# Moving the slot-table loads of the layer-0 build-and-sum phase from the GpSimd queue to the ScalarE queue

A Trainium2 kernel in raw Bass, reviewed for correctness before it was run.

## The reference

~~~python
import numpy as np
import jax
import jax.numpy as jnp
def _softmax(x, axis=-1):
    return jax.nn.softmax(x, axis=axis)
def _gelu(x):
    return jax.nn.gelu(x, approximate=True)
def _silu(x):
    return jax.nn.silu(x)
def _sigmoid(x):
    return jax.nn.sigmoid(x)
def _layernorm(x, axis=-1, eps=1e-05):
    m = jnp.mean(x, axis=axis, keepdims=True)
    v = jnp.var(x, axis=axis, keepdims=True)
    return (x - m) / jnp.sqrt(v + eps)
def _scatter_add(tgt, idx, src, axis=0):
    return tgt.at[idx].add(src)
def _segment_sum(src, seg, n):
    return jax.ops.segment_sum(src, seg, n)
kernel_name = 'mk_gnn_preln_d2_gnn_r8_7bb3ac'
def setup_inputs(seed: int=0):
    np.random.seed(seed)
    _w = jnp.asarray
    def _rec_inputs():
        import jax
        import jax.numpy as jnp
        _gk = jax.random.key(seed)
        x = -0.000202 + 1 * jax.random.normal(jax.random.fold_in(_gk, 1), (6250, 64), jnp.float32)
        src = jax.random.randint(jax.random.fold_in(_gk, 2), (200000,), 0, 6250, jnp.int32)
        dst = jax.random.randint(jax.random.fold_in(_gk, 3), (200000,), 0, 6250, jnp.int32)
        _o = jnp.argsort(dst, stable=True)
        src = src[_o]
        dst = dst[_o]
        return (x, src, dst)
    x, src, dst = _rec_inputs()
    def _L0_gnn_setup():
        import jax, jax.numpy as jnp
        import numpy as np
        key = jax.random.key(seed)
        k1, k2, k3 = jax.random.split(key, 3)
        N, E, D = (12500, 156250, 64)
        feat = jax.random.normal(k1, (N, D), dtype=jnp.float32)
        src = jax.random.randint(k2, (E,), 0, N, dtype=jnp.int32)
        dst = jax.random.randint(k3, (E,), 0, N, dtype=jnp.int32)
        return {'feat': feat, 'src': src, 'dst': dst, 'n_nodes': N}
    _L0_gnn_all = _L0_gnn_setup()
    _L0_gnn_in = {k: v for k, v in _L0_gnn_all.items() if k in ()}
    del _L0_gnn_all
    def _L1_gnn_setup():
        import jax, jax.numpy as jnp
        import numpy as np
        N_NODES = 12500
        N_EDGES = 150000
        HID = 64
        N_LAYERS = 3
        GAMMA = -0.45
        ZETA = 1.05
        key = jax.random.key(seed)
        ks = jax.random.split(key, 8)
        s = 0.05
        return {'features': jax.random.normal(ks[0], (N_NODES, HID), jnp.float32), 'nb_W': jax.random.normal(ks[1], (N_LAYERS, HID, HID), jnp.float32) * s, 'nb_b': jnp.zeros((N_LAYERS, HID), jnp.float32), 'self_W': jax.random.normal(ks[2], (N_LAYERS, HID, HID), jnp.float32) * s, 'self_b': jnp.zeros((N_LAYERS, HID), jnp.float32), 'att1_W': jax.random.normal(ks[3], (N_LAYERS, 2 * HID, HID), jnp.float32) * s, 'att1_b': jnp.zeros((N_LAYERS, HID), jnp.float32), 'att2_W': jax.random.normal(ks[4], (N_LAYERS, HID, 1), jnp.float32) * s, 'att2_b': jnp.zeros((N_LAYERS, 1), jnp.float32), 'row': jax.random.randint(ks[5], (N_EDGES,), 0, N_NODES, jnp.int32), 'col': jax.random.randint(ks[6], (N_EDGES,), 0, N_NODES, jnp.int32)}
    _L1_gnn_all = _L1_gnn_setup()
    _L1_gnn_in = {k: v for k, v in _L1_gnn_all.items() if k in ('nb_W', 'nb_b', 'self_W', 'self_b', 'att1_W', 'att1_b', 'att2_W', 'att2_b')}
    del _L1_gnn_all
    return {'x': x, 'src': src, 'dst': dst, 'L1_gnn_nb_W': _L1_gnn_in['nb_W'], 'L1_gnn_nb_b': _L1_gnn_in['nb_b'], 'L1_gnn_self_W': _L1_gnn_in['self_W'], 'L1_gnn_self_b': _L1_gnn_in['self_b'], 'L1_gnn_att1_W': _L1_gnn_in['att1_W'], 'L1_gnn_att1_b': _L1_gnn_in['att1_b'], 'L1_gnn_att2_W': _L1_gnn_in['att2_W'], 'L1_gnn_att2_b': _L1_gnn_in['att2_b']}
def reference(x, src, dst, L1_gnn_nb_W, L1_gnn_nb_b, L1_gnn_self_W, L1_gnn_self_b, L1_gnn_att1_W, L1_gnn_att1_b, L1_gnn_att2_W, L1_gnn_att2_b):
    import jax
    import jax.numpy as jnp
    def _L0_gnn_ref(feat, src, dst, n_nodes):
        import jax, jax.numpy as jnp
        import numpy as np
        messages = feat[src]
        out = jax.ops.segment_sum(messages, dst, num_segments=n_nodes)
        return out
    def _L1_gnn_ref(features, nb_W, nb_b, self_W, self_b, att1_W, att1_b, att2_W, att2_b, row, col):
        import jax, jax.numpy as jnp
        import numpy as np
        N_NODES = 12500
        N_EDGES = 150000
        HID = 64
        N_LAYERS = 3
        GAMMA = -0.45
        ZETA = 1.05
        n = features.shape[0]
        x = features
        out = features
        for l in range(N_LAYERS):
            f1 = jax.nn.relu(x[row] @ nb_W[l] + nb_b[l])
            f2 = jax.nn.relu(x[col] @ self_W[l] + self_b[l])
            h = jax.nn.relu(jnp.concatenate([f1, f2], axis=1) @ att1_W[l] + att1_b[l])
            log_alpha = (h @ att2_W[l] + att2_b[l])[:, 0]
            mask = jnp.clip(jax.nn.sigmoid(log_alpha) * (ZETA - GAMMA) + GAMMA, 0.0, 1.0)
            rowsum = jax.ops.segment_sum(mask, row, num_segments=n) + 1e-06
            d_inv_sqrt = jnp.clip(rowsum ** (-0.5), 0.0, 10.0)
            vals = mask * d_inv_sqrt[row] * d_inv_sqrt[col]
            x = jax.ops.segment_sum(vals[:, None] * x[col], row, num_segments=n)
            out = out + x
        return out
    h = jnp.maximum(_layernorm(x, axis=-1), 0.0)
    x = x + _L0_gnn_ref(h, src, dst, 6250)
    h = jnp.maximum(_layernorm(x, axis=-1), 0.0)
    x = x + _L1_gnn_ref(h, L1_gnn_nb_W, L1_gnn_nb_b, L1_gnn_self_W, L1_gnn_self_b, L1_gnn_att1_W, L1_gnn_att1_b, L1_gnn_att2_W, L1_gnn_att2_b, src, dst)
    return x
_drawn_inputs = setup_inputs
def setup_inputs(seed=0):
    import zlib
    import numpy as np
    out = dict(_drawn_inputs(seed))
    spreads = {'L1_gnn_nb_b': (0.0, 0.8),
     'L1_gnn_self_b': (0.0, 0.8),
     'L1_gnn_att1_b': (0.0, 0.8),
     'L1_gnn_att2_b': (0.0, 0.8)}
    factors = {'L1_gnn_nb_W': 8.0, 'L1_gnn_self_W': 8.0, 'L1_gnn_att1_W': 8.0, 'L1_gnn_att2_W': 8.0}
    for name, (base, spread) in spreads.items():
        noise = np.random.default_rng([zlib.crc32(name.encode()), seed]).standard_normal(out[name].shape)
        drawn = base * np.exp(spread * noise) if base else spread * noise
        out[name] = jnp.asarray(drawn.astype(out[name].dtype))
    for name, factor in factors.items():
        out[name] = (out[name] * factor).astype(out[name].dtype)
    return out
~~~

## The kernel before

This version passed the check below.

Parts that the change does not touch are left out, as marked.

~~~python
import concourse.bass as bass
from concourse import mybir
from collections import namedtuple
from contextlib import ExitStack, contextmanager
F32 = mybir.dt.float32
BF16 = mybir.dt.bfloat16
FP8 = mybir.dt.float8e4
I32 = mybir.dt.int32
U8 = mybir.dt.uint8
ALU = mybir.AluOpType
ACT = mybir.ActivationFunctionType
X = mybir.AxisListType.X
P = 128
PARTS = 3
CH = 8
HOT = 56
COLS = 6
GROUPS = 6
WIN = COLS * GROUPS
BLOCK_KEY = 64
RANK0 = 8
GAMMA, ZETA = -0.45, 1.05
EPS_LN, EPS_SUM, D_MAX = 1e-5, 1e-6, 10.0
# ... lines 24 to 40 left out
def phase(nc, names, again=False):
    with ExitStack() as st:
        sems = {n: st.enter_context(nc.semaphore(n)) for n in names.split()}
# ... lines 44 to 64 left out
def make_plan(x, src, dst, nb_w, out, cap):
# ... lines 66 to 76 left out
    k.NBP = (k.NB // 4 + 1) * 4
    k.HALF = P // 2
    assert k.NT >= WIN and k.NB < BLOCK_KEY
    return k
def allocate(nc, k, st):
    def sb(name, shape, dt):
        return st.enter_context(nc.sbuf_tensor(name, shape, dt))
# ... lines 84 to 109 left out
    k.spill_sems = {n: st.enter_context(nc.semaphore("spill_" + n)) for n in names.split()}
def allocate_sort(nc, k, st):
    def sb(name, shape, dt):
        return st.enter_context(nc.sbuf_tensor(name, shape, dt))
# ... lines 114 to 122 left out
def constants(nc, k):
    with phase(nc, "iota_done made step") as (s, block):
        @block.gpsimd
        def _(pool):
            nc.gpsimd.iota(k.iota[:, :], [[1, P]], base=0, channel_multiplier=0,
                           allow_small_or_imprecise_dtypes=True).then_inc(s["iota_done"], 1)
            nc.gpsimd.iota(k.pcol[:, :], [[0, 1]], base=0, channel_multiplier=1,
                           allow_small_or_imprecise_dtypes=True).then_inc(s["iota_done"], 1)
        @block.vector
# ... lines 132 to 151 left out
def load_inputs(nc, k, src, dst, x):
    whole = k.N // P
    tiles = -(-k.NT // P)
    full = k.E // (P * P)
    chunks, last = divmod(k.E - full * P * P, P)
    n_loads = 2 * (1 + (chunks > 0) + (last > 0))
    with ExitStack() as st:
        def sb(name, shape, dt):
            return st.enter_context(nc.sbuf_tensor(name, shape, dt))
# ... lines 161 to 167 left out
        turn_ps = [[st.enter_context(nc.psum_tensor(f"end_ps{e}_{i}", [P, 4, P], F32)) for i in range(-(-tiles // 4))]
                   for e in range(2)]
        with phase(nc, "padded loaded rows_padded rows_loaded converted turned taken counted step") as (s, block):
            @block.sync
            def _(sp):
                sp.wait_ge(s["padded"], 2)
                for e, ends in enumerate((src, dst)):
                    sp.dma_start(raw[e][:, 0:full, :],
                                 ends[0:full * P * P].rearrange("(j q e) -> q j e", q=P, e=P)).then_inc(s["loaded"], 16)
                    if chunks:
                        at = full * P * P
                        sp.dma_start(raw[e][0:chunks, full, :],
                                     ends[at:at + chunks * P].rearrange("(q e) -> q e", e=P)).then_inc(s["loaded"], 16)
                    if last:
                        sp.dma_start(raw[e][chunks:chunks + 1, full, 0:last],
                                     ends[k.E - last:k.E].rearrange("(q e) -> q e", q=1)).then_inc(s["loaded"], 16)
                sp.wait_ge(s["rows_padded"], 1)
# ... lines 185 to 202 left out
            def _(dve):
# ... lines 204 to 215 left out
                nc.vector.tensor_reduce(sooner_n[:, :], sooner[:, :, :], X, ALU.add).then_inc(s["counted"], 1)
                for e, ends in enumerate((k.srci, k.dsti)):
                    dve.wait_ge(s["turned"], e + 1)
                    for i, t in enumerate(turn_ps[e]):
                        z = min(4 * P, k.NT - i * 4 * P)
                        move = nc.vector.tensor_copy(ends[:, i * 4 * P:i * 4 * P + z],
# ... lines 222 to 237 left out
def sort_edges(nc, k):
    NB, NBP, HALF = k.NB, k.NBP, k.HALF
    with ExitStack() as st:
        def sb(name, shape, dt):
            return st.enter_context(nc.sbuf_tensor(name, shape, dt))
        def ps(name, shape, dt=F32):
            return st.enter_context(nc.psum_tensor(name, shape, dt))
# ... lines 245 to 252 left out
        hot = sb("hot_w", [P, 2, COLS, GROUPS, NBP], BF16)
        value = sb("value_w", [P, 2, WIN, 2 * HALF], BF16)
        twin = sb("twin", [P, 2, COLS - 1, WIN], BF16)
        sooner = sb("sooner_w", [P, 2, GROUPS, NBP], BF16)
        picked = sb("picked_w", [P, COLS, GROUPS, NBP], BF16)
        folded = sb("folded_w", [P, WIN, NBP // 2], BF16)
        spread = sb("spread", [P, WIN, P], BF16)
        bins = sb("bins", [2 * HALF, 2, P], U8)
        sooner_ps = [ps(f"sooner_ps{i}", [P, GROUPS, NBP]) for i in range(2)]
        rank_ps = [ps(f"rank_ps{i}", [P, WIN]) for i in range(2)]
        bins_ps = [ps(f"bins_ps{i}", [2 * HALF, P]) for i in range(2)]
        by_column = hot[:, :, :, :, :].rearrange("p b a g n -> p b (a g) n")
        picked_cols = picked[:, :, :, :].rearrange("p a g n -> p (a g) n")
        with phase(nc, "passed keyed placed blocks_wide places_wide hot_ready twins_ready values_ready prefixed prefix_ready "
                       "picked folded ranked ranks_wide spread scattered bins_ready noted stored0 stored1 value_ready "
                       "root_ready step pool_step") as (s, block):
            stored = [s["stored0"], s["stored1"]]
            @block.gpsimd
            def _(pool):
                def fetch_key(c, b):
                    at = bass.ds(pool.value_load(k.starts[0:1, bass.ds(c, 1)]), WIN)
                    pool.tensor_tensor(local[:, b, :], k.key[:, at], k.bases[:, bass.ds(c, 1)].to_broadcast([P, WIN]),
                                       ALU.subtract).then_inc(s["keyed"], 1)
                def fetch_places(c, b):
                    at = bass.ds(pool.value_load(k.starts[0:1, bass.ds(c, 1)]), WIN)
                    pool.tensor_copy(place_w[:, b, :, :], k.place1[:, :, at]).then_inc(s["placed"], 1)
                def note_spills(c, b, step):
                    wait_count(pool, s, s["ranks_wide"], c + 3)
                    at = bass.ds(pool.value_load(k.starts[0:1, bass.ds(c, 1)]), WIN)
                    step(pool.tensor_scalar(off[:, :], rank_few[:, b, :], -(RANK0 + 0.5 * (k.CAP - 1)), None, ALU.add))
                    step(pool.tensor_tensor(off[:, :], off[:, :], off[:, :], ALU.mult))
# ... lines 284 to 395 left out
            def _(sp):
                for b in range(2):
                    sp.sem_inc(stored[b], 16)
                def row(c, b, nth, first):
                    wait_count(sp, s, s["bins_ready"], c + 3)
                    sp.dma_start(k.slots_dram[:, bass.ds(c, 1), :].rearrange("r c e -> r (c e)"), bins[:, b, :])\
                        .then_inc(stored[b], 16)
                each_row(sp, NB, row)
# ... lines 404 to 406 left out
            def _(dve):
# ... lines 408 to 422 left out
                def set_values(c, b):
                    dve.wait_ge(s["hot_ready"], c + 3)
                    dve.wait_ge(s["placed"], c + 3)
                    dve.wait_ge(s["scattered"], c + 1)
                    nc.vector.tensor_tensor(value[:, b, :, HALF:HALF + NBP], by_column[:, b, :, :],
                                            place_w[:, b, 1, :].unsqueeze(2).to_broadcast([P, WIN, NBP]), ALU.mult)
                    dve.wait_ge(s["places_wide"], c + 3)
# ... lines 430 to 496 left out
def count_spills(nc, k):
    spans = [(a, min(a + 512, k.NT)) for a in range(0, k.NT, 512)]
    with ExitStack() as st:
        col_ps = [st.enter_context(nc.psum_tensor(f"col_ps{i}", [P, 512], F32)) for i in range(len(spans))]
        all_f = st.enter_context(nc.sbuf_tensor("all_f", [1, len(spans)], F32))
        with phase(nc, "summed step") as (s, block):
            @block.tensor
            def _(pe):
                for i, (a, z) in enumerate(spans):
                    last = nc.tensor.matmul(col_ps[i][:, 0:z - a], k.ones[:, :], k.spill[:, a:z], start=True, stop=True)
                last.then_inc(s["summed"], 1)
            @block.vector
            def _(dve):
                step = Chain(dve, s["step"])
                dve.wait_ge(s["summed"], 1)
                for i, (a, z) in enumerate(spans):
                    dve.tensor_copy(k.col_spills[:, a:z], col_ps[i][0:1, 0:z - a])
                    last = dve.tensor_reduce(all_f[:, i:i + 1], col_ps[i][0:1, 0:z - a], X, ALU.add)
# ... lines 515 to 517 left out
def spilled_edges(nc, k, stored, gathers, by, acc, width, stage):
    NB, D = k.NB, k.D
# ... lines 520 to 522 left out
    with nc.If(spilled > 0):
        with spill_phase(nc, k) as (s, block):
            @block.sync
            def _(sp):
                for rows, table in stored:
                    sp.dma_start(table.rearrange("(b p) d -> p b d", p=P), rows).then_inc(s["spill_stored"], 16)
                sp.wait_ge(s["spill_stored"], 16 * len(stored))
            for engine in (block.gpsimd, block.tensor, block.scalar, block.vector):
                engine(idle)
        with nc.Fori(0, k.NT) as t:
            in_col = nc.values_load(k.col_spills[0:1, bass.ds(t, 1)], skip_runtime_bounds_check_because="only tested")
            with nc.If(in_col > 0):
                spilled_column(nc, k, t, gathers, by, acc, width, stage, group, n)
        nc.all_engine_barrier()
def spilled_column(nc, k, t, gathers, by, acc, width, stage, group, n):
    NB, D = k.NB, k.D
    with ExitStack() as st:
        def sb(name, shape, dt):
            return st.enter_context(nc.sbuf_tensor(name + "_" + stage, shape, dt))
# ... lines 542 to 549 left out
        total_ps = [st.enter_context(nc.psum_tensor(f"sp_ps{i}_{stage}", [P, group, width], F32)) for i in range(n)]
        with spill_phase(nc, k) as (s, block):
            block.sync(idle)
            @block.gpsimd
            def _(pool):
                pool.wait_ge(s["picked"], 1)
                for i, (table, _e) in enumerate(gathers):
                    pool.indirect_dma_start(out=row[:, i, :], out_offset=None, in_=table,
                                            in_offset=bass.IndirectOffsetOnAxis(ap=index[:, i:i + 1], axis=0),
                                            bounds_check=NB * P - 1, oob_is_err=False).then_inc(s["gathered_rows"], 16)
            @block.tensor
# ... lines 561 to 572 left out
            def _(dve):
                step = Chain(dve, s["step"])
                edge = bass.ds(t, 1)
                for i, (_t, end) in enumerate(gathers):
                    last = dve.tensor_single_scalar(index[:, i:i + 1], end[:, edge], NB * P - 1, ALU.min)
                last.then_inc(s["picked"], 1)
# ... lines 579 to 582 left out
                step(dve.tensor_scalar(block_hot[:, :], k.iota[:, 0:NB], ends_f[:, 0:1], k.spill[:, edge],
                                       ALU.is_equal, ALU.mult))
                dve.wait_ge(s["gathered_rows"], 16 * len(gathers))
                summed = 1
                if stage == "masks":
                    step(dve.tensor_tensor(row[:, 0, :], row[:, 0, :], row[:, 1, :], ALU.add))
                    step(dve.scalar_tensor_tensor(row[:, 0, :], row[:, 0, :], 0.0, k.w3[:, :], ALU.max, ALU.mult))
                    dve.tensor_reduce(logit[:, :], row[:, 0, :], X, ALU.add).then_inc(s["multiplied"], 1)
                    dve.wait_ge(s["multiplied"], 2)
                    step(dve.tensor_scalar(logit[:, :], logit[:, :], ZETA - GAMMA, GAMMA, ALU.mult, ALU.add))
                    step(dve.tensor_scalar(logit[:, :], logit[:, :], 0.0, 1.0, ALU.max, ALU.min))
                    dve.tensor_copy(k.spill_mask[:, edge], logit[:, :])
                    step(dve.tensor_scalar(spread[:, :, 0], block_hot[:, :], logit[:, 0:1], None, ALU.mult))
                    summed = 3
                else:
                    if stage == "messages":
                        step(dve.tensor_tensor(block_hot[:, :], block_hot[:, :],
                                               k.spill_mask[:, edge].to_broadcast([P, NB]), ALU.mult))
                    step(dve.tensor_tensor(spread[:, :, :], block_hot[:, :].unsqueeze(2).to_broadcast([P, NB, D]),
                                           row[:, 0, :].unsqueeze(1).to_broadcast([P, NB, D]), ALU.mult))
                dve.sem_inc(s["placed"], 1)
                dve.wait_ge(s["multiplied"], summed)
                for i in range(n):
                    part, share = acc[:, i * group:(i + 1) * group, :], total_ps[i][:, :, :]
                    if stage == "messages":
                        wide = k.inv[:, i * group:(i + 1) * group].unsqueeze(2).to_broadcast([P, group, D])
                        step(dve.tensor_tensor(spread[:, i * group:(i + 1) * group, :], share, wide, ALU.mult))
                        share = spread[:, i * group:(i + 1) * group, :]
                    last = dve.tensor_tensor(part, part, share, ALU.add)
                step(last)
def each_unit(eng, k, lags, do):
    NG, pairs = k.NG, (k.NB - 1) // 2
    def pair(i):
        return [Unit(u=i * (2 * NG) + (NG + n), r=i * 2 + (1 + n % 2), g=n // 2, h=n % 2, slot=n % NG, half=(NG + n) % 2,
                     uses=i * 2 + (1 + n // NG), m=i * NG + (NG + n // 2), i=i, alone=False) for n in range(2 * NG)]
    def run(before, units):
        for n in range(len(units)):
            do([(before + units)[len(before) + n - lag] if len(before) + n >= lag else None for lag in range(lags)])
    alone = [Unit(u=g, r=0, g=g, h=1, slot=g, half=g % 2, uses=0, m=g, i=-1, alone=True) for g in range(NG)]
    run([], alone + pair(0))
    with eng.Fori(1, pairs) as i:
        run(pair(i - 1), pair(i))
    tail = pair(pairs - 1)
    for n in range(1, lags):
        do([tail[len(tail) - 1 + n - lag] if lag >= n else None for lag in range(lags)])
def build_and_sum(nc, k):
    NB, G, NG, D = k.NB, k.G, k.NG, k.D
    N_SUMS = NG + NG * ((NB - 1) // 2)
    WORDS = P // 4
    chunks = [(a, min(a + 2, NG)) for a in range(0, NG - 1, 2)]
    chunks[-1] = (chunks[-1][0], NG)
    chunk_of = [max(c for c, (a, z) in enumerate(chunks) if a <= g) for g in range(NG)]
    with ExitStack() as st:
        def sb(name, shape, dt):
            return st.enter_context(nc.sbuf_tensor(name, shape, dt))
        def ps(name, shape, dt=F32):
            return st.enter_context(nc.psum_tensor(name, shape, dt))
        places = sb("places", [P, 2, 2, NB * P], U8)
        hot = sb("hot", [P, NG, 4, G * P], U8)
        counts = sb("counts", [P, 2, G, P], BF16)
        rows = sb("rows", [P, 2, PARTS * D], BF16)
        word_ps = [ps(f"word_ps{i}", [P, 2, G, WORDS]) for i in range(2)]
        cnt_ps = [ps(f"cnt_ps{i}", [P, 8, P]) for i in range(2)]
        sum_ps = [ps(f"l0_ps{i}", [P, G, D]) for i in range(2)]
        sems = " ".join([f"stored{g}" for g in range(NG)] + [f"places_in{c}_{h}" for c in range(len(chunks)) for h in range(2)])
        with phase(nc, "passed hotT turned hot_ready counted counts_ready "
                       "rows_ready summed added step " + sems) as (s, block):
            stored = [s[f"stored{g}"] for g in range(NG)]
            places_in = [[s[f"places_in{c}_{h}"] for h in range(2)] for c in range(len(chunks))]
            @block.gpsimd
            def _(pool):
                def load(c, h, r):
                    a, z = chunks[c]
                    for e in range(2):
                        tile = k.slots_dram[bass.ds(r + e * k.HALF, 1), a * G:z * G, :]
                        pool.dma_start(places[:, h, e, a * G * P:z * G * P],
                                       tile.rearrange("r c e -> (r c e)").partition_broadcast(P))\
                            .then_inc(places_in[c][h], 16)
                for c in range(len(chunks)):
                    load(c, 1, 0)
                for c in range(len(chunks)):
                    load(c, 0, 1)
                for c, (a, z) in enumerate(chunks):
                    wait_count(pool, s, s["hotT"], z)
                    load(c, 1, 2)
                with pool.Fori(1, (NB - 1) // 2) as i:
                    for c, (a, z) in enumerate(chunks):
                        for h in range(2):
                            wait_count(pool, s, s["hotT"], NG + (i - 1) * (2 * NG) + 2 * (z - 1) + h + 1)
                            load(c, h, i * 2 + 1 + h)
            @block.sync
            def _(sp):
                def store(recent):
                    n = recent[0]
                    wait_count(sp, s, s["hotT"], n.u + 1)
                    wait_count(sp, s, s["hot_ready"], n.u + 1)
                    sp.dma_start(k.hot_dram[bass.ds(n.r, 1), :, n.g, :, :].rearrange("r p a b -> (r p) a b"),
                                 hot[:, n.slot, 0:3, :]).then_inc(stored[n.slot], 16)
                each_unit(sp, k, 1, store)
                for g in range(NG):
                    sp.wait_ge(stored[g], 16 * NB)
            def at_least(eng, sem, value):
                if not isinstance(value, int) or value > 0:
                    eng.wait_ge(sem, value)
            def reused(eng, n):
                at_least(eng, stored[n.slot], n.uses * 16)
            @block.tensor
            def _(pe):
                def turn(n):
                    pe.wait_ge(s["hotT"], n.u + 1)
                    at_least(pe, s["hot_ready"], n.u - 1)
                    hold_waits(pe, s)
                    for end in range(2):
                        for j in range(G):
                            last = nc.tensor.matmul(word_ps[n.half][:, end, j, :],
                                                    hot[:, n.slot, end, j * P:(j + 1) * P].bitcast(FP8), k.pack[:, :],
                                                    start=True, stop=True)
                    last.then_inc(s["turned"], 1)
                def count(n):
                    pe.wait_ge(s["hot_ready"], n.u + 1)
                    at_least(pe, s["counts_ready"], n.u - 1)
                    hold_waits(pe, s)
                    for j in range(G):
                        last = nc.tensor.matmul(cnt_ps[n.half][:, j, :], hot[:, n.slot, 2, j * P:(j + 1) * P].bitcast(FP8),
                                                hot[:, n.slot, 3, j * P:(j + 1) * P].bitcast(FP8), start=True, stop=True)
                    last.then_inc(s["counted"], 1)
                def add_up(n):
                    opens, closes = n.alone or n.h == 0, n.alone or n.h == 1
                    pe.wait_ge(s["counts_ready"], n.u + 1)
                    pe.wait_ge(s["rows_ready"], n.r + 1)
                    if opens:
                        back = 1 if n.g == 0 else 3 if n.g == 1 else 2
                        at_least(pe, s["added"], n.m - back + 2)
                    hold_waits(pe, s)
                    for j in range(G):
                        for part in range(PARTS):
                            last = nc.tensor.matmul(sum_ps[n.g % 2][:, j, :], counts[:, n.half, j, :],
                                                    rows[:, n.h, part * D:(part + 1) * D],
                                                    start=opens and j == 0 and part == 0, stop=closes and part == PARTS - 1,
                                                    skip_group_check=True)
                    last.then_inc(s["summed"], 1)
                def step(recent):
                    for n, do in zip(recent, (turn, count, add_up)):
                        if n is not None:
                            do(n)
                each_unit(pe, k, 3, step)
            @block.scalar
            def _(act):
                def take_words(n):
                    act.wait_ge(s["turned"], n.u + 1)
                    reused(act, n)
                    at_least(act, s["counted"], n.u - NG + 1)
                    nc.scalar.activation(hot[:, n.slot, 2:4, :].rearrange("p a e -> p (a e)").bitcast(I32),
                                         word_ps[n.half][:, :, :, :].rearrange("p a j w -> p (a j w)"),
                                         ACT.Copy).then_inc(s["hot_ready"], 1)
                def take_counts(n):
                    act.wait_ge(s["counted"], n.u + 1)
                    nc.scalar.activation(counts[:, n.half, :, :], cnt_ps[n.half][:, 0:G, :], ACT.Copy)\
                        .then_inc(s["counts_ready"], 1)
                    if n.g == 0:
                        fetch_rows(n)
                def fetch_rows(n):
                    if not (n.alone or n.h == 0 and isinstance(n.i, int) and n.i == 0):
                        act.wait_ge(s["summed"], n.u - 1)
                    nc.scalar.activation(rows[:, n.h, :].rearrange("p (a d) -> p a d", d=D),
                                         k.table_s[:, bass.ds(n.r, 1), :, :].rearrange("p r a d -> p (r a) d"),
                                         ACT.Copy).then_inc(s["rows_ready"], 1)
                def step(recent):
                    for n, do in zip(recent, (take_words, take_counts)):
                        if n is not None:
                            do(n)
                each_unit(act, k, 2, step)
            @block.vector
            def _(dve):
                dve.memset(k.one, 0.0).then_inc(s["added"], 1)
                dve.wait_ge(s["added"], 1)
                def find(n):
                    dve.wait_ge(places_in[chunk_of[n.g]][n.h], n.i * 32 + 32 * (1 + n.h))
                    reused(dve, n)
                    dve.tensor_scalar(hot[:, n.slot, 0:2, :], places[:, n.h, :, n.g * G * P:(n.g + 1) * G * P], k.pcol1[:, 0:1],
                                      float(HOT), ALU.is_equal, ALU.mult).then_inc(s["hotT"], 1)
                def add_in(n):
                    if n.h == 1:
                        dve.wait_ge(s["summed"], n.u + 1)
                        part = k.one[:, n.g * G:(n.g + 1) * G, :]
                        dve.tensor_tensor(part, part, sum_ps[n.g % 2][:, :, :], ALU.add).then_inc(s["added"], 1)
                def step(recent):
                    for n, do in ((recent[0], find), (recent[3], add_in)):
                        if n is not None:
                            do(n)
                each_unit(dve, k, 4, step)
                dve.wait_ge(s["added"], N_SUMS + 1)
def second_table(nc, k):
    with phase(nc, "value_ready root_ready step") as (s, block):
        block.scalar(sqrt_on_act(nc, k, s))
        @block.vector
        def _(dve):
            step = Chain(dve, s["step"])
            step(dve.tensor_tensor(nodes(k, k.res), nodes(k, k.res), k.one, ALU.add))
            normalise(k, s, step, nodes(k, k.res), nodes(k, k.cur), k.one)
def allocate_layers(nc, k, st):
    def sb(name, shape, dt):
        return st.enter_context(nc.sbuf_tensor(name, shape, dt))
    k.w1 = sb("w1", [k.D, 2 * k.D], F32)
    k.b1 = sb("b1", [2 * k.D, 1], F32)
    k.w2 = sb("w2", [2 * k.D, 2 * k.D], F32)
    k.b2 = sb("b2", [P, 2 * k.D], F32)
    k.w3 = sb("w3", [P, k.D], F32)
    k.b3 = sb("b3", [P, 1], F32)
    k.mask = sb("mask", [P, k.NB * k.NB], F32)
    k.sums = sb("sums", [P, k.NB], F32)
def node_products(nc, k, l, w):
    D, NB, BLK = k.D, k.NB, 4
    spans = [(a, min(a + BLK, NB)) for a in range(0, NB, BLK)]
    n = len(spans)
    with ExitStack() as st:
        def sb(name, shape, dt):
            return st.enter_context(nc.sbuf_tensor(name, shape, dt))
        def ps(name, shape, dt=F32):
            return st.enter_context(nc.psum_tensor(name, shape, dt))
# ... lines 803 to 808 left out
        with phase(nc, "cleared weights turned curT_ready hidden hid_ready attended taken first_ready rest_ready second_ready third_ready res_added", again=True) as (s, block):
            @block.sync
            def _(sp):
                def col(a):
                    return a[bass.ds(l, 1), :].rearrange("o d -> d o")
                at = bass.ds(l, 1)
                loads = [
                    (k.w1[:, 0:D], w.nb_w[at, :, :].rearrange("o a b -> (o a) b")),
                    (k.w1[:, D:2 * D], w.self_w[at, :, :].rearrange("o a b -> (o a) b")),
                    (k.b1[0:D, :], col(w.nb_b)), (k.b1[D:2 * D, :], col(w.self_b)),
                    (k.b2[:, D:2 * D], w.att1_b[at, :].rearrange("o d -> (o d)").partition_broadcast(P)),
                    (k.w3[:, :], w.att2_w[at, :, :].rearrange("o d x -> (o d x)").partition_broadcast(P)),
                    (k.b3[:, :], w.att2_b[at, :].rearrange("o x -> (o x)").partition_broadcast(P)),
                ]
                for dst, src in loads:
# ... lines 824 to 865 left out
            def _(act):
# ... lines 867 to 874 left out
                for m in range(n + 1):
# ... lines 876 to 882 left out
                    if m >= 1:
                        relu(m - 1)
            @block.gpsimd
            def _(pool):
                pool.tensor_tensor(k.res[:, :], k.res[:, :], k.cur[:, :], ALU.add).then_inc(s["res_added"], 1)
                for m, (a, z) in enumerate(spans):
                    pool.wait_ge(s["first_ready"], m + 1)
                    if m >= 4:
# ... lines 891 to 920 left out
def edge_masks(nc, k):
    NB, G, NG, D = k.NB, k.G, k.NG, k.D
    SUMS_AT = max(0, NG - 2)
    with ExitStack() as st:
        def sb(name, shape, dt):
            return st.enter_context(nc.sbuf_tensor(name, shape, dt))
        def ps(name, shape, dt=F32):
            return st.enter_context(nc.psum_tensor(name, shape, dt))
        hotT = sb("hotT_a", [P, 2, NG, 2, G * P], U8)
        hot = sb("hot_a", [P, 2, NG, G * P], U8)
        rows = sb("rows_a", [P, 2, PARTS * D], BF16)
# ... lines 932 to 939 left out
        with phase(nc, "passed rows_ready gathered weigh logits gated parts_ready summed taken step pool_step "
# ... lines 941 to 944 left out
            def _(sp):
                def row(r, b, nth, first):
                    tiles = k.hot_dram[bass.ds(r, 1), :, :, :, :].rearrange("r p g a b -> (r p) g a b")
                    for g in range(NG):
                        if not first:
                            wait_count(sp, s, s["gathered"], (r - 1) * NG + g + 1)
                        sp.dma_start(hotT[:, b, g, :, :], tiles[:, g, 0:2, :]).then_inc(loaded[b][g], 16)
                    wait_count(sp, s, s["summed"], r + 1)
                    sp.dma_start(hot[:, b, :, :], tiles[:, :, 2, :]).then_inc(src_loaded[b], 16)
                each_row(sp, NB, row)
            @block.tensor
            def _(pe):
                pe.sem_inc(s["summed"], 2)
                pe.sem_inc(s["gathered"], NG)
                def gather(q, r, g, b, nth):
# ... lines 960 to 964 left out
                    for j in range(G):
                        d = (g * G + j)
                        for end in range(2):
                            for part in range(PARTS):
                                table = rows[:, b, part * D:(part + 1) * D] if end == 0 else k.table_d[:, d, part, :]
                                last = nc.tensor.matmul(pre_ps[g][:, j, :], hotT[:, b, g, end, j * P:(j + 1) * P].bitcast(FP8),
                                                        table, start=end + part == 0, stop=end == 1 and part == 2)
                    last.then_inc(s["gathered"], 1)
# ... lines 973 to 991 left out
            def _(act):
# ... lines 993 to 996 left out
                def row(r, b, nth, first):
                    if not first:
                        act.wait_ge(s["gathered"], r * NG)
                    nc.scalar.activation(rows[:, b, :].rearrange("p (a d) -> p a d", d=D),
                                         k.table_s[:, bass.ds(r, 1), :, :].rearrange("p r a d -> p (r a) d"),
                                         ACT.Copy).then_inc(s["rows_ready"], 1)
                    if not first:
                        gates(r - 1, 1 - b)
                each_row(act, NB, row)
                gates(NB - 1, 0)
            @block.gpsimd
            def _(pool):
                def row(r, b, nth, first):
# ... lines 1010 to 1013 left out
                    step(pool.tensor_scalar(fresh[:, :], fresh[:, :], 0.0, 1.0, ALU.max, ALU.min))
                    pool.tensor_copy(k.mask[:, bass.ds(r * NB, NB)], fresh[:, :])
                    step(pool.tensor_copy(parts[:, :, 0], fresh[:, :]))
                    step(pool.tensor_tensor(fresh[:, :], fresh[:, :], parts[:, :, 0], ALU.subtract))
# ... lines 1018 to 1023 left out
            def _(dve):
# ... lines 1025 to 1030 left out
                def take(r, b):
                    dve.wait_ge(s["summed"], r + 3)
                    dve.tensor_reduce(k.sums[:, bass.ds(r, 1)], total_ps[:, 0:PARTS], X, ALU.add).then_inc(s["taken"], 1)
                def row(r, b, nth, first):
                    for g in range(NG):
# ... lines 1036 to 1064 left out
def sum_messages(nc, k):
    NB, G, NG, D = k.NB, k.G, k.NG, k.D
    Q = NB * NG
    LATE = min(5, NG - 1)
    LOW = min(4, G - 1)
    with ExitStack() as st:
        def sb(name, shape, dt):
            return st.enter_context(nc.sbuf_tensor(name, shape, dt))
        def ps(name, shape, dt=F32):
            return st.enter_context(nc.psum_tensor(name, shape, dt))
# ... lines 1075 to 1082 left out
        with phase(nc, "passed gathered low_scaled high_scaled rest_ready third_ready added taken row_done "
# ... lines 1084 to 1091 left out
            def _(sp):
                def row(r, b, nth, first):
                    for g in range(NG):
                        if not first:
                            wait_count(sp, s, s["added"], (r - 1) * NG + g + 1)
                        sp.dma_start(hot[:, b, g, :, :],
                                     k.hot_dram[bass.ds(r, 1), :, g, 1:3, :].rearrange("r p a b -> (r p) a b"))\
                            .then_inc(loaded[b][g], 16)
                each_row(sp, NB, row)
# ... lines 1101 to 1134 left out
            def _(act):
                act.sem_inc(s["row_done"], 2)
                act.sem_inc(s["high_scaled"], 3)
                def finish(r, b):
                    act.wait_ge(s["taken"], r + 3)
                    nc.scalar.activation(k.cur[:, bass.ds(r * D, D)], total[:, b, :], ACT.Copy, scale=k.inv[:, bass.ds(r, 1)])\
                        .then_inc(s["row_done"], 1)
                def row(r, b, nth, first):
                    for g in range(NG):
# ... lines 1144 to 1147 left out
                        for j in range(LOW, G):
                            last = nc.scalar.activation(message[:, g, j, 0, :], high_ps[(b * NG + g) % 3][:, j - LOW, :],
                                                        ACT.Copy, scale=k.mask[:, bass.ds(r * NB + g * G + j, 1)])
                        last.then_inc(s["high_scaled"], 1)
                    if not first:
# ... lines 1153 to 1155 left out
                act.wait_ge(s["row_done"], NB + 2)
            @block.gpsimd
            def _(pool):
                def row(r, b, nth, first):
# ... lines 1160 to 1167 left out
            def _(dve):
# ... lines 1169 to 1179 left out
                def row(r, b, nth, first):
                    for g in range(NG):
# ... lines 1182 to 1185 left out
                        dve.tensor_tensor(message[:, g, 0:LOW, 0, :], low_ps[(b * NG + g) % 3][:, 0:LOW, :],
                                          k.mask[:, bass.ds(r * NB + g * G, LOW)].unsqueeze(2).to_broadcast([P, LOW, D]),
                                          ALU.mult).then_inc(s["low_scaled"], 1)
                        late(r, g, b, 2, first, third)
# ... lines 1190 to 1209 left out
def gnn(nc, x, src, dst, nb_w, nb_b, self_w, self_b, att1_w, att1_b, att2_w, att2_b, out, cap=P):
# ... lines 1211 to 1214 left out
    k.slots_dram = nc.dram_tensor("slots_scratch", [2 * k.HALF, k.NB, P], U8).ap()
    k.hot_dram = nc.dram_tensor("hot_scratch", [k.NB, P, k.NG, 3, k.G * P], U8).ap()
    k.rows_a_dram = nc.dram_tensor("rows_a_scratch", [k.NB * P, k.D], F32).ap()
    k.rows_b_dram = nc.dram_tensor("rows_b_scratch", [k.NB * P, k.D], F32).ap()
    with ExitStack() as st:
# ... lines 1220 to 1229 left out
        allocate_layers(nc, k, st)
        with nc.Fori(0, k.L) as l:
            node_products(nc, k, l, w)
            edge_masks(nc, k)
# ... lines 1234 to 1240 left out
_INS = ["x", "src", "dst", "L1_gnn_nb_W", "L1_gnn_nb_b", "L1_gnn_self_W", "L1_gnn_self_b",
        "L1_gnn_att1_W", "L1_gnn_att1_b", "L1_gnn_att2_W", "L1_gnn_att2_b"]
def kernel(**inputs):
# ... lines 1244 to 1249 left out
    for name in _INS:
        a = _np.ascontiguousarray(inputs[name])
        arrays[f"in_{name}"] = a
        args.append(nc.dram_tensor(f"in_{name}", a.shape, _mybir.dt.from_np(a.dtype), kind="ExternalInput").ap())
    shape = inputs["x"].shape
    args.append(nc.dram_tensor("out_0", shape, _mybir.dt.float32, kind="ExternalOutput").ap())
# ... lines 1256 to 1259 left out
~~~

## The change

The `places` tiles of `build_and_sum` are now fetched by DMAs issued from ScalarE instead of GpSimd, so descriptors come from the hardware generator and do not depend on GpSimd's access to the SBUF port pair it shares with VectorE. The separate GpSimd program with its own loop and its waits on `hotT` goes away. Each refill is issued inside `take_words`, right after the last group of a chunk has been turned. That point already implies that VectorE has finished reading the chunk, and the refill fetches the row two ahead (`n.r + 2`) into the same half.

~~~diff
--- before.py
+++ after.py
@@ -630,8 +630,9 @@
     N_SUMS = NG + NG * ((NB - 1) // 2)
     WORDS = P // 4
     chunks = [(a, min(a + 2, NG)) for a in range(0, NG - 1, 2)]
     chunks[-1] = (chunks[-1][0], NG)
+    last_of = {z - 1: c for c, (a, z) in enumerate(chunks)}
     chunk_of = [max(c for c, (a, z) in enumerate(chunks) if a <= g) for g in range(NG)]
     with ExitStack() as st:
         def sb(name, shape, dt):
             return st.enter_context(nc.sbuf_tensor(name, shape, dt))
@@ -648,29 +649,8 @@
         with phase(nc, "passed hotT turned hot_ready counted counts_ready "
                        "rows_ready summed added step " + sems) as (s, block):
             stored = [s[f"stored{g}"] for g in range(NG)]
             places_in = [[s[f"places_in{c}_{h}"] for h in range(2)] for c in range(len(chunks))]
-            @block.gpsimd
-            def _(pool):
-                def load(c, h, r):
-                    a, z = chunks[c]
-                    for e in range(2):
-                        tile = k.slots_dram[bass.ds(r + e * k.HALF, 1), a * G:z * G, :]
-                        pool.dma_start(places[:, h, e, a * G * P:z * G * P],
-                                       tile.rearrange("r c e -> (r c e)").partition_broadcast(P))\
-                            .then_inc(places_in[c][h], 16)
-                for c in range(len(chunks)):
-                    load(c, 1, 0)
-                for c in range(len(chunks)):
-                    load(c, 0, 1)
-                for c, (a, z) in enumerate(chunks):
-                    wait_count(pool, s, s["hotT"], z)
-                    load(c, 1, 2)
-                with pool.Fori(1, (NB - 1) // 2) as i:
-                    for c, (a, z) in enumerate(chunks):
-                        for h in range(2):
-                            wait_count(pool, s, s["hotT"], NG + (i - 1) * (2 * NG) + 2 * (z - 1) + h + 1)
-                            load(c, h, i * 2 + 1 + h)
             @block.sync
             def _(sp):
                 def store(recent):
                     n = recent[0]
@@ -727,15 +707,24 @@
                             do(n)
                 each_unit(pe, k, 3, step)
             @block.scalar
             def _(act):
+                def load(c, h, r):
+                    a, z = chunks[c]
+                    for e in range(2):
+                        tile = k.slots_dram[bass.ds(r + e * k.HALF, 1), a * G:z * G, :]
+                        act.dma_start(places[:, h, e, a * G * P:z * G * P],
+                                      tile.rearrange("r c e -> (r c e)").partition_broadcast(P))\
+                            .then_inc(places_in[c][h], 16)
                 def take_words(n):
                     act.wait_ge(s["turned"], n.u + 1)
                     reused(act, n)
                     at_least(act, s["counted"], n.u - NG + 1)
                     nc.scalar.activation(hot[:, n.slot, 2:4, :].rearrange("p a e -> p (a e)").bitcast(I32),
                                          word_ps[n.half][:, :, :, :].rearrange("p a j w -> p (a j w)"),
                                          ACT.Copy).then_inc(s["hot_ready"], 1)
+                    if n.g in last_of:
+                        load(last_of[n.g], n.h, n.r + 2)
                 def take_counts(n):
                     act.wait_ge(s["counted"], n.u + 1)
                     nc.scalar.activation(counts[:, n.half, :, :], cnt_ps[n.half][:, 0:G, :], ACT.Copy)\
                         .then_inc(s["counts_ready"], 1)
@@ -750,8 +739,12 @@
                 def step(recent):
                     for n, do in zip(recent, (take_words, take_counts)):
                         if n is not None:
                             do(n)
+                for c in range(len(chunks)):
+                    load(c, 1, 0)
+                for c in range(len(chunks)):
+                    load(c, 0, 1)
                 each_unit(act, k, 2, step)
             @block.vector
             def _(dve):
                 dve.memset(k.one, 0.0).then_inc(s["added"], 1)
~~~

## The check

The check is the build for the chip, then a run in the instruction-level simulator with its race detector on. The run must end, and the outputs must be finite and agree with the reference within bounds. The ways it can end:

A. it passes
B. a data race: two accesses to the same memory (SBUF, PSUM or DRAM) that nothing orders, a PSUM bank conflict among them
C. a semaphore race: a wait that different increments can meet, or an increment or clear that is not ordered with a wait and can change what the wait sees
D. deadlock or hang: instructions wait on each other for ever, whether the build finds the cycle, the simulator stops, or the run times out
E. NaN or inf turns up in an output or on the way
F. wrong values: finite, but they differ from the reference by more than the check allows
G. a read of memory that was never written or still holds another tile's data, or an access out of bounds
H. the build refuses the kernel: no space, an operand or instruction that the hardware rules do not allow, or a check of the builder such as low-precision accumulation
I. the chip stops the program with an error

## The review, before the run

Sizes: 6250 nodes give NB = 49. The indexing `r * NB + g * G + j` implies G = NG = 7, and pairs = 24. `chunks` is (0,2), (2,4), (4,7), so `last_of` is {1:0, 3:1, 6:2}.

**Reuse of `places` inside the phase.** VectorE reads it in `find` and increments `hotT`. TensorE waits `hotT >= n.u + 1` before it increments `turned`. ScalarE waits `turned >= n.u + 1` before it reaches `load`. The unit that triggers a refill is the last of its chunk and half, so every earlier reader is covered. The previous load into those bytes was waited for by `find`. Safe, provided the DMA stays behind the waits that precede the activation.

**Row mapping.** The lone units have r = 0, h = 1 and fetch row 2. Pair i has r = 2i+1+h and fetches 2(i+1)+1+h, which is what the next pair reads. Correct.

**Deadlock.** A refill is issued 7 to 10 units before its first consumer, while the pipeline lags are at most 3. The new DMAs add no wait on ScalarE. Safe.

**Legality.** An HWDGE load with a partition broadcast is already used on the sync queue. The destination spans 128 partitions and the dtype is unchanged. A phase with no GpSimd program already exists (`second_table`). Safe.

**Bounds at the end.** In the last trip, i = 23, `n.r` is 47 and 48, so `load` fetches rows 49 and 50, and 113 and 114 with `e * k.HALF`. `slots_dram` has 128 rows, and `bins[:, b, :]` stores all of them. NBP is 52, so these rows are computed too. No out-of-bounds access and no unwritten read.

**Counts on `places_in`, over the whole phase.**
- `find` waits for `n.i * 32 + 32 * (1 + n.h)`. The last wait is 23·32 + 64 = 800 for h = 1 and 23·32 + 32 = 768 for h = 0.
- The old program issued 25 loads for h = 1 and 24 for h = 0, at 32 each. That matches exactly, so every load was observed.
- The new program issues 1 + 1 + 24 = 26 loads for h = 1, which is 832. For h = 0 it issues 1 + 24 = 25, which is 800.

One refill per chunk and half is therefore never waited for. That is 3 × 2 × 2 = 12 DMAs, all writing `places`.

**What happens to those 12 DMAs.** Nothing at the end of the phase covers them. Sync waits only on `stored[g]` and VectorE only on `added`. The ScalarE program ends after `each_unit`. A block barrier orders engines, not these ScalarE DMAs in flight; the Trainium skill's DMA page names the full completion semaphore as the ordering an author has. The older code follows this by ending with explicit waits such as `sp.wait_ge(stored[g], 16 * NB)`.

`places` takes 2·2·49·128 = 25088 bytes per partition and is released when `build_and_sum` returns. `allocate_layers` then allocates `w1`, `w2`, `mask` and others, and `node_products` allocates more. Those very likely take the same bytes. Their memsets, loads and writes have no order against the unobserved writes, so a happens-before detector reports a write-write race.

The same DMAs also increment `places_in` after its last wait. If the omitted part of `phase` clears its semaphores on exit, that clear is unordered with the increments, and the report would be a semaphore race instead. `again=True` on a looped phase suggests that clearing belongs to repeated phases, and this phase is not marked so.

**Numerics.** The same bytes reach the same consumers, so no change in values is expected if the late writes land early.

**Least trusted place.** `load(last_of[n.g], n.h, n.r + 2)` in the final trip, with no closing wait on `places_in`.

A 9%, B 53%, C 29%, D 2%, E 1%, F 2%, G 2%, H 2%, I 0%

Forecast: B.

## The result

The version failed with a data race.

~~~text
RaceCondition: Single-core race (core 0)
WRITE(b2) without proper synchronization with prior op WRITE(places) that updates places_in0_0 to 784, but this WRITE only waited on places_in0_0 >= 768. The prior op is SDMA packets on HWDGE queue of Activation (qActDynamicHW) engines 0,1,2,3,4,5,6,7,8,9,10,11,12,13,14,15 (#294 on engine 0).
Prior Instruction I-3526 : ACT DMACopy out=[dt.uint8@places_set:[[25088, 128], [1, 1792]], R64[Activation_bcreg0_lo:Activation_bcreg0_hi]] in=[dt.uint8@slots_scratch_set:R[Activation_tmp_3524][[0, 128], [1, 1792]], R64[Activation_bcreg0_lo:Activation_bcreg0_hi]] queue=qActDynamicHW mode=Copy oob_is_err=True cce_op=AluOpType.bypass single_packet=False ant_dge_precooked=True  update:S[places_in0_0]+=16
Current Instruction I-4494 : DVE Memset out=[dt.float32@b2_set:[[128, 128], [1, 64]]] mode=Const constant=0 
~~~

## The repair

A later version passed the same check. Against the failing version:

~~~diff
--- before.py
+++ after.py
@@ -739,18 +739,21 @@
                 def step(recent):
                     for n, do in zip(recent, (take_words, take_counts)):
                         if n is not None:
                             do(n)
                 for c in range(len(chunks)):
                     load(c, 1, 0)
                 for c in range(len(chunks)):
                     load(c, 0, 1)
                 each_unit(act, k, 2, step)
+                for c in range(len(chunks)):
+                    for h in range(2):
+                        act.wait_ge(places_in[c][h], 32 * (NB // 2 + 1 + h))
             @block.vector
             def _(dve):
                 dve.memset(k.one, 0.0).then_inc(s["added"], 1)
                 dve.wait_ge(s["added"], 1)
                 def find(n):
                     dve.wait_ge(places_in[chunk_of[n.g]][n.h], n.i * 32 + 32 * (1 + n.h))
                     reused(dve, n)
                     dve.tensor_scalar(hot[:, n.slot, 0:2, :], places[:, n.h, :, n.g * G * P:(n.g + 1) * G * P], k.pcol1[:, 0:1],
                                       float(HOT), ALU.is_equal, ALU.mult).then_inc(s["hotT"], 1)
~~~

## Why

**The fault.** The change moves the refills of `places` to ScalarE and issues one from every unit that ends a chunk:

`if n.g in last_of: load(last_of[n.g], n.h, n.r + 2)`

Nothing excludes the last trip of `each_unit`. Its refills fetch rows that no later pair reads, so no `find` waits for them. The phase also has no closing wait on `places_in`.

**The arithmetic.** With 6250 nodes NB is 49, so `pairs` is 24. Each `load` is two DMAs of +16, that is +32 per call.

- The old GpSimd program made 25 loads per chunk for h = 1 (800) and 24 for h = 0 (768). `find` waits for `n.i * 32 + 32 * (1 + n.h)`, which at i = 23 is 800 for h = 1 and 768 for h = 0. Every load was observed.
- The new program makes 26 loads per chunk for h = 1 (832) and 25 for h = 0 (800). The `find` waits did not change. One load per chunk and half is left over, which is 12 DMAs in all.

**The message.** `places_in0_0` is chunk 0, h = 0. VectorE's last wait on it is 768. The prior op "updates places_in0_0 to 784", so it is the first DMA (e = 0) of the 25th load on that semaphore. ScalarE issues that load at i = 23, from the unit with g = 1 and h = 0, for row 47 + 2 = 49. The shape agrees: 1792 bytes per partition is 2 · G · P with G = 7, and the step of 25088 is the row of `places`, 2 · 2 · 49 · 128.

The other side is a VectorE memset of 64 columns of `b2`. `places` is released when `build_and_sum` returns, and `allocate_layers` allocates `b2` later. The detector pairs the two writes, so they share bytes. VectorE's only knowledge of that semaphore is 768. ScalarE issued the DMA before its program ended, but an issued DMA has not necessarily landed.

**The repair.** After `each_unit`, ScalarE waits on every `places_in[c][h]` for `32 * (NB // 2 + 1 + h)`. With NB = 49 this is 800 for h = 0 and 832 for h = 1, the exact totals. ScalarE cannot finish its part of the phase until all 12 leftover DMAs have landed. Later code is then ordered behind them through the end of the phase.

This is a cure and not a silencing: the wait covers the data of the very DMAs at fault, and it names the full count. All the added lines belong to it. The useless fetches of rows 49 and 50, with their partners `k.HALF` higher, are still made. Skipping the refill in the last trip would also leave nothing unobserved (not run).

**Not settled.** The addresses of `places` and `b2` are not printed. The detector reports one conflict, so the evidence does not show which of the other leftover DMAs also meet later tensors. The end of `phase` is left out, so whether a clear of the semaphores there was a second fault cannot be told. The repaired version passes either way.

## On a chip

The hazard would exist on a chip too: the Trainium skill's DMA page says that only the full completion count shows that the data has landed, so a late refill could overwrite the freshly cleared `b2` with slot bytes. `second_table` uses the sums of this phase and so appears to run between it and the layers (its call is among the lines left out), so the write may usually land in time; nothing shown measures that.

## The review in hindsight

The review forecast B and named the cause. The deciding step was counting `places_in` over the whole phase instead of per trip: "The new program issues 1 + 1 + 24 = 26 loads for h = 1, which is 832. For h = 0 it issues 1 + 24 = 25, which is 800." Set against last waits of 800 and 768, this leaves 12 DMAs unobserved. The message's 784 against 768 is the first of them on its semaphore. The review then asked who owns the bytes of `places` next and named the memsets after `allocate_layers`, which is where the report fell.

One figure is too narrow: "A refill is issued 7 to 10 units before its first consumer". Within the pairs a two-group chunk gives 14 − 2 = 12 units, so the range is 7 to 12. The conclusion that nothing deadlocks is unaffected.

## What to carry to other kernels

When a prefetch moves into a loop that runs in step with its consumer, count its issues against its waits over the whole loop: one prologue load per buffer plus one refill in every trip issues one load more per buffer than is consumed. Give each surplus DMA a wait for its full count before its buffer is released, or do not issue it in the last trip. That the fetched data is never read does not make it harmless, because the write still lands in memory that the next phase may own.
